# Two cross-attention layers, each followed by a routed mixture of experts

A Trainium2 kernel in raw Bass, and a series of changes to it. Each change is traced through the code, then its result is given.

The kernel runs two layers of cross-attention over 77 keys on 2048 tokens held in `x` as 16 tiles of 128, each layer followed by experts chosen by a router. Layer 0 sends every token to four of 32 experts and adds a shared expert; layer 1 sends it to one of eight. In each attention phase the four engines other than SP walk the same software-pipelined steps, `attention_steps`, with matmuls and transposes on the PE into `bank[0]` to `bank[7]`, layer norms, maxima and routing on the DVE, exponentials and copies on ACT, and subtraction and, in layer 1, gathers and scatters on the Pool. Token ids are scattered into `table_d`, and the planned rows are gathered back as `places` and turned into per-tile index columns. Counting semaphores order the engines inside a phase, and `phase_barrier` drains all five between phases.

## The inputs

The reference program's inputs, by name, type and shape:

~~~text
x: float32 [2, 1024, 256]
ctx_1024: float32 [2, 77, 256]
fside_1x1xSxS2_0: float32 [1, 1, 1024, 77]
mask_BxSxS2_if1: int32 [2, 1024, 77]
L0_xattn_Wq: float32 [256, 256]
L0_xattn_Wk: float32 [256, 256]
L0_xattn_Wv: float32 [256, 256]
L0_xattn_Wo: float32 [256, 256]
L0_ffn_router_w: float32 [32, 256]
L0_ffn_router_bias: float32 [32]
L0_ffn_gate_w: float32 [32, 128, 256]
L0_ffn_up_w: float32 [32, 128, 256]
L0_ffn_down_w: float32 [32, 256, 128]
L0_ffn_sgate_w: float32 [512, 256]
L0_ffn_sup_w: float32 [512, 256]
L0_ffn_sdown_w: float32 [256, 512]
L1_xattn_Wq: float32 [256, 256]
L1_xattn_bq: float32 [256]
L1_xattn_Wk: float32 [256, 256]
L1_xattn_bk: float32 [256]
L1_xattn_Wv: float32 [256, 256]
L1_xattn_bv: float32 [256]
L1_xattn_Wo: float32 [256, 256]
L1_xattn_bo: float32 [256]
L1_ffn_gate_w: float32 [8, 256]
L1_ffn_gate_b: float32 [8]
L1_ffn_expert_bias: float32 [8]
L1_ffn_w1: float32 [8, 256, 1024]
L1_ffn_b1: float32 [8, 1024]
L1_ffn_w2: float32 [8, 1024, 256]
L1_ffn_b2: float32 [8, 256]
~~~

## The kernel

This version passes the check below. Parts that the changes do not touch are left out, as marked.

~~~python
from contextlib import ExitStack
import concourse.bass as bass
import numpy as np
from concourse import mybir
F32 = mybir.dt.float32
BF16 = mybir.dt.bfloat16
I32 = mybir.dt.int32
U32 = mybir.dt.uint32
ALU = mybir.AluOpType
ACT = mybir.ActivationFunctionType
AX = mybir.AxisListType
P = 128
B, S, D = 2, 1024, 256
S2 = 77
N = B * S
NT = N // P
RK = 64
FIRST = 4
TB = S // P
KC = D // P
H, DH = 16, 16
HG = 4
NG = H // HG
PC = (H * S2 + P - 1) // P
LASTROWS = H * S2 - (PC - 1) * P
VC = DH + 1
E0, TOPK, F0 = 32, 4, 128
FS = 512
EP = E0 // (NT // 2)
E1, F1 = 8, 1024
FC1 = F1 // P
JT = N // P
# ... lines 33 to 36 left out
EPS = 1e-5
MASKED = -1e30
SKIP = 1 << 20
HEAD0 = [P * c // S2 for c in range(PC)]
def need(eng, sem, n):
    if not isinstance(n, int) or n > 0:
        eng.wait_ge(sem, n)
def landed(i, n, per=1):
    return 16 * per * (i // n + 1)
def turns(tiles, v, n=4):
    return (tiles - v + n - 1) // n
def build(nc, A):
    ctx = ExitStack()
    with ctx:
        def sb(name, shape, dt=F32):
            return ctx.enter_context(nc.sbuf_tensor(name, shape, dt))
        def sem(name):
            return ctx.enter_context(nc.semaphore(name))
        def cut(region, at, shape, dt=F32):
            n = int(np.prod(shape))
            words = n if dt in (F32, I32, U32) else (n + 1) // 2
            v = region[:, at:at + words]
            if dt != F32:
                v = v.bitcast(dt)
            if len(shape) > 1:
                names = "abcd"[:len(shape)]
                v = v.rearrange(f"p ({' '.join(names)}) -> p {' '.join(names)}",
                                **dict(zip(names, shape)))
            return v, at + words
        v_rows = [nc.dram_tensor(f"v_rows{l}", (B, H * S2, DH), F32).ap() for l in range(2)]
        table_d = [nc.dram_tensor(f"table{l}", (P * (c + 1), 1), I32).ap() for l, c in enumerate((ROWS0, ROWS1))]
        xn_d = [nc.dram_tensor(f"normed{l}", (N, D), F32).ap() for l in range(2)]
        x3_d = nc.dram_tensor("x3", (N, D), F32).ap()
        y_d = nc.dram_tensor("expert_out", (TILES0 * P, D), F32).ap()
        R1 = sb("R1", [P, KC * E0 * 2 * F0])
        R2 = sb("R2", [P, E1 * FC1 * D])
        X = sb("X", [P, NT * D])
        U = sb("U", [P, 11600])
# ... lines 75 to 101 left out
        k_sb, o2 = cut(U, o - 2 * TOPK * D, (B * S2,))
        zeros, o2 = cut(U, o2, (ROWS0,), I32)
        ctxT, o2 = cut(U, o2, (KC, B * S2))
        bv_b, o2 = cut(U, o2, (D,))
        assert o2 <= o - 632
        vf, o2 = cut(U, o - 632, (B * PC, DH))
        v_sb, o2 = cut(U, o2, (B, D))
        bo_row, o3 = cut(U, o, (D,))
        assert o3 <= 11600 and o2 <= 11600
        b2_b, o = cut(U, 0, (E1, D))
        b1_of = []
        for i in range(2):
            v, o = cut(U, o, (FC1,))
            b1_of.append(v)
        x3g, y1 = [], []
        for i in range(2):
            for lst in (x3g, y1):
                v, o = cut(U, o, (D,))
                lst.append(v)
        beside_b = o
        assert o + 2 * NT * E1 <= 11600
        hs = [None, None]
        o = temp_at
# ... lines 125 to 150 left out
        iota_e = sb("iota_e", [P, E0])
        part_id = sb("part_id", [P, 1])
        tok_id = sb("tok_id", [P, NT], I32)
        skip_id = sb("skip_id", [P, ROWS1], I32)
        mask_k = sb("mask_k", [P, HG])
        mask_v = sb("mask_v", [P, PC, 3])
        neg_half = sb("neg_half", [P, 1])
        bqk = sb("bqk", [P, 2, KC])
        bq4 = sb("bq4", [P, KC])
        b1T = sb("b1T", [P, E1, FC1])
        rw = [sb("rw0", [P, KC, E0]), sb("rw1", [P, KC, E1])]
        rb = [sb("rb0", [P, 1, E0]), sb("rb1", [P, 2, E1])]
        xn = [sb(f"xn{i}", [P, D]) for i in range(2)]
        xr = [sb(f"xr{i}", [P, D]) for i in range(2)]
        xT = sb("xT", [P, KC, P])
        xrT = sb("xrT", [P, KC, P])
        qz = sb("qz", [P, KC, 2, P])
        o_sb = sb("o_sb", [P, D])
        oT = sb("oT", [P, KC, P])
# ... lines 170 to 214 left out
        bank = [ctx.enter_context(nc.psum_tensor(f"bank{i}", [P, 512], F32)) for i in range(8)]
        phase_end = sem("phase_end")
        phases = [0]
        def phase_barrier(eng, k):
            eng.drain().then_inc(phase_end, 1)
            eng.wait_ge(phase_end, 5 * k)
# ... lines 221 to 240 left out
            def __init__(self, prefix, **turns):
                self.prefix, self.turns = prefix, turns
            def __missing__(self, name):
                n = self.turns.get(name)
                full = f"{self.prefix}_{name}"
                self[name] = [sem(f"{full}{i}") for i in range(n)] if n else sem(full)
                return self[name]
        KV = Sems("kv")
        AT, ATL = Sems("at"), [Sems(f"at{l}", gath=2) for l in range(2)]
        RT, RTL = Sems("rt", saved=2), [Sems("rt0", scat=2), Sems("rt1")]
        SH = Sems("sh", rows=4, gu_mm=2)
        EX = [Sems("ex0", gath=4, out=4), Sems("ex1", gath=4, gath3=2, out=4)]
# ... lines 253 to 266 left out
        def par(j, n=2):
            return (place[0] + j) % n
        def attention_steps(eng, step):
            steps(eng, step, -5, 4, 10, NT + 2, 2)
        def shared_steps(eng, step):
            steps(eng, step, -2, 4, NT - 4, NT - 1, 4)
        def experts0_steps(eng, step):
            steps(eng, step, -6, 4, PLAN0 - 8, TILES0 - 1, 4)
        def experts1_steps(eng, step):
            steps(eng, step, -5, 4, PLAN1 - 8, TILES1 - 1, 4)
        def load_expert(eng, regs, i, v, ne):
            eng.reg_load(regs[v], plan_e[0:1, bass.ds(i, 1)])
            return expert(eng, regs, v, ne)
# ... lines 280 to 285 left out
        def expert(eng, regs, v, ne):
            return eng.snap(regs[v], min_val=0, max_val=ne - 1)
        def wait_apart(eng, sem, n):
            eng.wait_ge(sem, n)
            if not isinstance(n, int):
                eng.sem_inc(waited_apart, 1)
        def on(t, j, tiles=NT):
            return not isinstance(t, int) or 0 <= t + j < tiles
# ... lines 294 to 306 left out
        def save_rows(sp, l, t, u):
            sp.wait_ge(RT["xn"], t + NT * l + 1)
            sp.dma_start(xn_d[l][bass.ds(t * P, P), :], xr[u][:, :]).then_inc(RT["saved"][u], 16)
        @block.sync
        def _(sp):
# ... lines 312 to 314 left out
            for name, dst in (("mask_k", mask_k), ("mask_v", mask_v), ("neg_half", neg_half), ("ident", ident),
                              ("iota_e", iota_e), ("part_id", part_id), ("tok_id", tok_id), ("skip_id", skip_id),
                              ("ones_row", ones_row)):
                sp.dma_start(dst[tuple(slice(None) for _ in dst.shape)], A[name]).then_inc(consts_in, 16)
            for name in ("Wq", "Wo"):
                sp.dma_start(attn_w[0][name], A[f"L0_{name}"]).then_inc(attn_in[0], 16)
            sp.dma_start(bias[0], A["bias0"]).then_inc(bias_in[0], 16)
            sp.dma_start(rw[0][:, :, :], A["rw0"]).then_inc(route_in[0], 16)
            sp.dma_start(rb[0][:, :, :], A["rb0"].partition_broadcast(P)).then_inc(route_in[0], 16)
            sp.wait_ge(zeros_set, 1)
            sp.dma_start(table_d[0][0:ROWS0 * P].rearrange("(p c) a -> p (c a)", p=P), zeros).then_inc(table_init, 16)
            sp.dma_start(table_d[0][ROWS0 * P:].rearrange("c a -> a c"), zeros[0:1, 0:P]).then_inc(table_init, 16)
            sp.wait_ge(consts_in, 16 * 9)
            sp.dma_start(table_d[1][0:ROWS1 * P].rearrange("(p c) a -> p (c a)", p=P),
                         skip_id[:, :]).then_inc(table_init, 16)
            sp.dma_start(table_d[1][ROWS1 * P:].rearrange("c a -> a c"), skip_id[0:1, :]).then_inc(table_init, 16)
            kv_values(sp, 0)
            sp.dma_start(sgu_w, A["sgu"]).then_inc(shared_in, 16)
            sp.dma_start(sdown_w, A["sdown"]).then_inc(shared_in, 16)
            for name in ("Wk", "Wv", "Wq", "Wo"):
                sp.dma_start(attn_w[1][name], A[f"L1_{name}"]).then_inc(attn_in[1], 16)
            sp.dma_start(b1T[:, :, :], A["b1"]).then_inc(b12_in, 16)
            sp.dma_start(bqk[:, :, :], A["bqk"]).then_inc(attn_in[1], 16)
            sp.dma_start(bv_b[0:S2, :], A["bv"].partition_broadcast(S2)).then_inc(attn_in[1], 16)
            sp.dma_start(bias[1].bitcast(I32), A["mask1"]).then_inc(bias_in[1], 16)
            sp.dma_start(rw[1][:, :, :], A["rw1"]).then_inc(route_in[1], 16)
            sp.dma_start(rb[1][:, :, :], A["rb1"].partition_broadcast(P)).then_inc(route_in[1], 16)
            with sp.Fori(0, NT // 2) as k:
                e = bass.ds(k * EP, EP)
                save_rows(sp, 0, 2 * k, 0)
                sp.dma_start(gu_w[:, :, e, :], A["gu"][:, :, e, :]).then_inc(experts0_in, 16)
# ... lines 346 to 358 left out
                    sp.dma_start(rows_in[u], xn_d[0][bass.ds(t * P, P), :]).then_inc(SH["rows"][u], 16)
            phase_barrier(sp, 2)
            def store(i):
                sp.wait_ge(EX[0]["y"], i + 1)
                sp.dma_start(y_d[bass.ds(i * P, P), :], y0[par(0, 4)]).then_inc(EX[0]["out"][par(0, 4)], 16)
            steps(sp, store, 0, 0, PLAN0 - 4, TILES0 - 1, 4)
            for u in range(4):
                sp.wait_ge(EX[0]["out"][u], 16 * turns(TILES0, u))
            phase_barrier(sp, 3)
            def save_x3(t):
                sp.wait_ge(AT["x"], NT + t + 1)
                sp.dma_start(x3_d[bass.ds(t * P, P), :],
                             x[:, bass.ds(t, 1), :].rearrange("p a n -> p (a n)")).then_inc(RTL[1]["x_saved"], 16)
            with sp.Fori(0, E1) as e:
                save_rows(sp, 1, 2 * e, 0)
                save_x3(2 * e)
                sp.dma_start(w1_w[:, :, bass.ds(e, 1), :], A["w1"][:, :, bass.ds(e, 1), :]).then_inc(w1_in, 16)
                save_rows(sp, 1, 2 * e + 1, 1)
                save_x3(2 * e + 1)
                sp.dma_start(w2_w[:, bass.ds(e, 1)], A["w2"][:, bass.ds(e, 1)]).then_inc(w2_in, 16)
            for u in range(2):
                sp.wait_ge(RT["saved"][u], 16 * NT)
            sp.wait_ge(RTL[1]["x_saved"], 16 * NT)
            phase_barrier(sp, 4)
            sp.dma_start(b2_b, A["b2"].partition_broadcast(P)).then_inc(b12_in, 16)
            phase_barrier(sp, 5)
            phase_barrier(sp, 6)
        def routing(pool, l):
            RL = RTL[l]
            if l == 0:
                pool.wait_ge(table_init, 64)
                pool.wait_ge(RT["slot"], 1)
                def step(t):
                    u = par(0)
                    need(pool, RL["scat"][u], 16 * TOPK * (t // 2))
                    pool.tensor_copy(tok_cur[u][:, :], tok_id[:, bass.ds(t, 1)]).then_inc(RL["cur"], 1)
                    pool.tensor_copy(slot_cur[u][:, :], slot[:, bass.ds(t * TOPK, TOPK)]).then_inc(RL["cur"], 1)
                    wait_apart(pool, RL["cur"], 2 * t + 2)
                    for j in range(TOPK):
                        pool.indirect_dma_start(
                            table_d[l], bass.IndirectOffsetOnAxis(slot_cur[u][:, j:j + 1], 0),
                            tok_cur[u][:, :], None).then_inc(RL["scat"][u], 16)
                steps(pool, step, 0, 2, NT, NT - 1, 2)
            if l == 0:
                for u in range(2):
                    pool.wait_ge(RL["scat"][u], 16 * TOPK * NT // 2)
            else:
                pool.wait_ge(RL["scattered"], 16 * NT)
            pool.wait_ge(RT["planned"], 8 * (l + 1))
            tiles = (PLAN0, PLAN1)[l]
            pool.indirect_dma_start(places[0:tiles, :], None, table_d[l].rearrange("(r p) a -> r (p a)", p=P),
                                    bass.IndirectOffsetOnAxis(plan_row[0:tiles, :], 0)).then_inc(RT["table"], 16)
        @block.gpsimd
        def _(pool):
            pool.memset(zeros, 0).then_inc(zeros_set, 1)
            pool.memset(qz[:, :, :, :], 0.0).then_inc(q_zero, 1)
            pool.memset(ones16[:, :], 1.0)
            tri_f = chosen[:, 0:2 * P // E0, :].rearrange("p t e -> p (t e)").bitcast(F32)
            pool.dma_start(tri_f, A["tri"]).then_inc(tri_in, 16)
            pool.wait_ge(tri_in, 16)
            nc.gpsimd.tensor_copy(tri[:, :], tri_f)
            def attention(l):
                T, TL = AT, ATL[l]
                def scatter(a):
                    pool.wait_ge(TL["slot"], a + 1)
                    pool.indirect_dma_start(
                        table_d[1], bass.IndirectOffsetOnAxis(slot[:, a:a + 1], 0),
                        tok_id[:, a:a + 1], None).then_inc(RTL[1]["scattered"], 16)
                def step(t):
                    n = t + NT * l
                    if on(t, -1):
                        pool.wait_ge(RT["ve"], n)
                        u = 2 + par(-1)
                        pool.tensor_tensor(rstd[:, u:u + 1], ve[:, u:u + 1], neg_half[:, :],
                                           ALU.pow).then_inc(RT["rstd"], 1)
                    if on(t, 3):
                        pool.wait_ge(T["ve"], n + 4)
                        u = par(3)
                        pool.tensor_tensor(rstd[:, u:u + 1], ve[:, u:u + 1], neg_half[:, :],
                                           ALU.pow).then_inc(T["rstd"], 1)
                    if l == 1 and isinstance(t, int) and t >= NT - 6:
                        for a in range(min(2 * (t - NT + 6), t - 4), min(2 * (t - NT + 7), t - 3)):
                            scatter(a)
                    if l == 1 and on(t, 5):
                        u = par(5)
                        need(pool, TL["x_comb"], t + 4)
                        pool.tensor_copy(slot_cur[u][:, :], slot[:, bass.ds((t + 5) * TOPK, TOPK)]).then_inc(
                            TL["slots"], 1)
                        wait_apart(pool, TL["slots"], t + 6)
                        for j in range(TOPK):
                            pool.indirect_dma_start(
                                yg[:, u * TOPK + j, :], None, y_d,
                                bass.IndirectOffsetOnAxis(slot_cur[u][:, j:j + 1], 0)).then_inc(TL["gath"][u], 16)
                    if on(t, 2):
                        u = par(2)
                        pool.wait_ge(T["mx"], 2 * n + 6)
                        s3 = sc[u].rearrange("p (h k) -> p h k", h=H)
                        pool.tensor_tensor(s3, s3, mx[u][:, :].unsqueeze(2).to_broadcast([P, H, S2]),
                                           ALU.subtract).then_inc(T["sub"], 1)
                attention_steps(pool, step)
                if l == 1:
                    scatter(NT - 1)
            pool.wait_ge(consts_in, 16 * 9)
            attention(0)
            phase_barrier(pool, 1)
            routing(pool, 0)
            phase_barrier(pool, 2)
            def rows_of_tile(i):
                u = par(0, 4)
                wait_apart(pool, EX[0]["idx"], i + 1)
                pool.indirect_dma_start(xg0[u], None, xn_d[0],
                                        bass.IndirectOffsetOnAxis(idx[u][:, :], 0)).then_inc(EX[0]["gath"][u], 16)
            steps(pool, rows_of_tile, 0, 0, PLAN0 - 4, TILES0 - 1, 4)
            phase_barrier(pool, 3)
# ... lines 473 to 477 left out
            def gather(dst, src, at, landed_on):
                pool.indirect_dma_start(dst, None, src, bass.IndirectOffsetOnAxis(at[:, :], 0),
                                        bounds_check=last_row, oob_is_err=False).then_inc(landed_on, 16)
            def rows(i, v):
                wait_apart(pool, X1["idx"], i + 1)
                gather(xg1[v], xn_d[1], idx[v], X1["gath"][v])
            def residual(i, u, v):
                wait_apart(pool, X1["idx_out"], i + 1)
                if not isinstance(i, int) or i > 1:
                    wait_apart(pool, X1["y2"], i - 1)
                gather(x3g[u], x3_d, idx_out[v], X1["gath3"][u])
            def results(i, u, v):
                wait_apart(pool, X1["y2"], i + 1)
                pool.indirect_dma_start(A["out"], bass.IndirectOffsetOnAxis(idx_out[v][:, :], 0), y1[u], None,
                                        bounds_check=last_row, oob_is_err=False).then_inc(X1["out"][v], 16)
            def step(s):
                if on(s, 5, TILES1):
                    rows(s + 5, par(5, 4))
                if on(s, 1, TILES1):
                    residual(s + 1, par(1), par(1, 4))
                if on(s, 0, TILES1):
                    results(s, par(0), par(0, 4))
# ... lines 500 to 504 left out
        def _(act):
# ... lines 506 to 508 left out
            def kv(l):
                K = KV
# ... lines 511 to 515 left out
            def attention(l):
                T, TL = AT, ATL[l]
                def transposed(n, g):
                    act.wait_ge(T["pt_mm"], 3 * n + g + 1)
                    act.activation(pT[:, 4 * g:4 * g + 4, :].rearrange("p c n -> p (c n)"), bank[5 + g][:, :],
                                   ACT.Copy).then_inc(T["pt"], 1)
                def step(t):
                    n = t + NT * l
                    if on(t, 0):
                        need(act, T["pv_mm"], n)
                        transposed(n, 0)
                    if on(t, 2):
                        act.wait_ge(T["xt_mm"], n + 3)
                        act.activation(xT[:, :, :].rearrange("p c n -> p (c n)"), bank[4][:, 0:D],
                                       ACT.Copy).then_inc(T["xt"], 1)
                    if on(t, 0):
                        transposed(n, 1)
                        act.wait_ge(T["pt_mm"], 3 * n + 3)
                        act.activation(pT[:, 8, :], bank[5][:, 0:P], ACT.Copy)
                        act.activation(pT[0:LASTROWS, 9, :], bank[5][0:LASTROWS, P:2 * P],
                                       ACT.Copy).then_inc(T["pt"], 1)
                    if on(t, 2):
                        act.wait_ge(T["q_mm"], n + 3)
                        for half in range(2):
                            r = slice(64 * half, 64 * half + 64)
                            if l == 0:
                                ins = act.activation(qz[r, :, half, :],
                                                     bank[4][r, 0:D].rearrange("p (c n) -> p c n", c=KC),
                                                     ACT.Copy, scale=DH ** -0.5)
                            else:
                                for c in range(KC):
                                    ins = act.activation(qz[r, c, half, :], bank[4][r, c * P:(c + 1) * P],
                                                         ACT.Identity, bias=bq4[r, c:c + 1], scale=DH ** -0.5)
                        ins.then_inc(T["q"], 1)
                    if on(t, 1):
                        u = par(1)
                        act.wait_ge(T["sub"], n + 2)
                        act.activation(sc[u], sc[u], ACT.Exp).then_inc(T["p"], 1)
                    if on(t, -1):
                        act.wait_ge(RT["xt_mm"], n)
                        act.activation(xrT[:, :, :].rearrange("p c n -> p (c n)"), bank[4][:, 0:D],
                                       ACT.Copy).then_inc(RT["xt"], 1)
                    if on(t, 0):
                        act.wait_ge(T["ot_mm"], n + 1)
                        act.activation(oT[:, :, :].rearrange("p c n -> p (c n)"), bank[7][:, 0:D],
                                       ACT.Copy).then_inc(T["ot"], 1)
                attention_steps(act, step)
# ... lines 563 to 567 left out
            def shared(t):
# ... lines 569 to 572 left out
                if on(t, 0):
                    act.wait_ge(SH["ht_mm"], t + 1)
                    need(act, SH["dn_mm"], t)
                    act.activation(hsT.rearrange("p c n -> p (c n)"), bank[5][:, :], ACT.Copy).then_inc(SH["ht"], 1)
                if on(t, 2):
                    act.wait_ge(SH["xt_mm"], t + 3)
# ... lines 579 to 583 left out
            def experts0(s):
# ... lines 585 to 589 left out
                if on(s, 1, TILES0):
                    act.wait_ge(X0["ht_mm"], s + 2)
                    act.activation(hT0[(u + 1) % 2], bank[4 + (u + 1) % 2][:, 0:P], ACT.Copy).then_inc(X0["ht"], 1)
                if on(s, 2, TILES0):
                    act.wait_ge(X0["h_mm"], s + 3)
# ... lines 595 to 599 left out
            phase_barrier(act, 5)
            X1 = EX[1]
            def experts1(s):
                u = par(0)
                if on(s, 0, TILES1):
                    for g in range(2):
                        act.wait_ge(X1["ht_mm"], 2 * s + g + 1)
                        if g == 0:
                            need(act, X1["dn_mm"], s)
                            act.wait_ge(X1["b1"], s + 1)
                        for c in range(4 * g, 4 * g + 4):
                            ins = act.activation(hT1[:, c, :], bank[5 + g][:, (c % 4) * P:(c % 4 + 1) * P], ACT.Relu,
                                                 bias=b1_of[u][:, c:c + 1])
                        ins.then_inc(X1["ht"], 1)
                if on(s, 2, TILES1):
                    act.wait_ge(X1["xt_mm"], s + 3)
                    act.activation(xgT1[u].rearrange("p c n -> p (c n)"), bank[0][:, 0:D],
                                   ACT.Copy).then_inc(X1["xt"], 1)
            experts1_steps(act, experts1)
            phase_barrier(act, 6)
        def batch(t, j):
            return (t + j) // TB
        @block.tensor
        def _(pe):
            pe.wait_ge(ctx_in, 16)
            def kv(l):
                K, W = KV, attn_w[l]
# ... lines 627 to 641 left out
            def attention(l):
                T, W = AT, attn_w[l]
# ... lines 644 to 654 left out
                def step(t):
                    n = t + NT * l
                    u = par(0)
                    if on(t, 0):
                        pe.wait_ge(T["p"], n + 1)
                        transpose_p(n, u, 0)
                    if l == 1 and on(t, -3):
                        TL = ATL[1]
                        if on(t, -2):
                            pe.wait_ge(RT["xt"], n - 1)
                        else:
                            pe.wait_ge(RT["lg"], NT * (l + 1))
                        pe.wait_ge(TL["chosen"], t - 2)
                        pe.matmul(bank[4][:, RK:RK + E1], tri[:, :], oh1[par(-3)], start=True, stop=False)
                        pe.wait_ge(TL["before"], t - 2)
                        pe.matmul(bank[4][:, RK:RK + E1], ones16[:, :], before1[:, bass.ds((t - 3) * E1, E1)],
                                  start=False, stop=True).then_inc(TL["rk_mm"], 1)
                    if on(t, -2):
                        R, ne = RT, (E0, E1)[l]
                        pe.wait_ge(R["xt"], n - 1)
                        for c in range(KC):
                            mm = pe.matmul(bank[4][:, 0:ne], xrT[:, c, :], rw[l][:, c, :], start=(c == 0),
                                           stop=(c == KC - 1))
                        mm.then_inc(R["lg_mm"], 1)
                    if on(t, -1):
                        pe.wait_ge(T["ot"], n)
# ... lines 681 to 686 left out
                    if on(t, 2):
                        v = par(2)
                        if on(t, -2):
                            pe.wait_ge(RT["lg"], n - 1)
                        pe.wait_ge(T["xn"], n + 3)
                        for c in range(KC):
# ... lines 693 to 776 left out
            def plan_experts(l):
                RL, tiles = RTL[l], (PLAN0, PLAN1)[l]
                pe.wait_ge(RT["planned"], 8 * (l + 1))
                pe.transpose(bank[7][0:1, 0:tiles], tile_e[0:tiles, :], ident[0:tiles, 0:tiles]).then_inc(
                    RT["turned"], 1)
            def plan_places(l):
                RL, tiles = RTL[l], (PLAN0, PLAN1)[l]
                pe.wait_ge(RT["places"], l + 1)
                pe.transpose(bank[5][:, 0:tiles], places_f[0:tiles, :], ident[0:tiles, 0:tiles]).then_inc(
                    RT["turned"], 1)
# ... lines 787 to 790 left out
                def hidden(a):
                    for c in range(KC):
                        mm = pe.matmul(bank[2 * v + a][:, :], xT[:, c, :], sgu_w[:, c, a * FS:(a + 1) * FS],
                                       start=(c == 0), stop=(c == KC - 1))
                    mm.then_inc(SH["gu_mm"][a], 1)
# ... lines 796 to 918 left out
        def _(dve):
            def tile_in_batch(t, j):
                return (t + j) % TB
            def column(dst, i, copied):
                dve.tensor_copy(dst[:, :], idx_all[:, bass.ds(i, 1)]).then_inc(copied, 1)
            def row_stats(R, u, t):
                dve.bn_stats(stat[:, u, :], x[:, bass.ds(t, 1), :].rearrange("p a n -> p (a n)")).then_inc(
                    R["stats"], 1)
            def mean_var(R, n, u):
                wait_apart(dve, R["stats"], 2 * n + 1)
                dve.bn_aggr(mv[:, u, :], stat[:, u, :]).then_inc(R["stats"], 1)
            def var_eps(R, n, u):
                dve.wait_ge(R["stats"], 2 * n + 2)
                dve.tensor_scalar(ve[:, u:u + 1], mv[:, u, 1:2], EPS, None, ALU.add).then_inc(R["ve"], 1)
            def layer_norm(R, dst, t, n, u):
                dve.wait_ge(R["rstd"], n + 1)
                dve.tensor_scalar(dst[:, :], x[:, bass.ds(t, 1), :].rearrange("p a n -> p (a n)"),
                                  mv[:, u, 0:1], rstd[:, u:u + 1], ALU.subtract, ALU.mult).then_inc(R["xn"], 1)
            def kv(l):
                K = KV
# ... lines 939 to 959 left out
            def values(l, lo, hi):
                K = KV
# ... lines 962 to 969 left out
            def attention(l):
                T, TL = AT, ATL[l]
                if l == 0:
                    dve.wait_ge(x_in, 16)
                if l == 1:
                    dve.wait_ge(bias_in[1], 16)
                    dve.wait_ge(route_in[1], 32)
                    dve.tensor_tensor(rb[1][:, 0, :], rb[1][:, 0, :], rb[1][:, 1, :], ALU.add).then_inc(
                        RTL[1]["bias"], 1)
                    dve.wait_ge(RTL[1]["bias"], 1)
                    dve.memset(before1[:, 0:E1], 0.0).then_inc(TL["before"], 1)
                def combine(t, j):
                    u = par(4) if j < 2 else par(3)
                    xt_ = x[:, bass.ds(t, 1), :].rearrange("p a n -> p (a n)")
                    if j == 0:
                        dve.wait_ge(TL["gath"][u], landed(t, 2, TOPK))
                    else:
                        dve.wait_ge(TL["summing"], 3 * t + j)
                    dve.scalar_tensor_tensor(
                        out=xt_, in0=yg[:, u * TOPK + j, :], scalar=wgt[:, bass.ds(t * TOPK + j, 1)],
                        in1=xt_, op0=ALU.mult, op1=ALU.add).then_inc(
                            TL["x_comb"] if j == TOPK - 1 else TL["summing"], 1)
                def maxima(n, u, g):
                    s3 = sc[u].rearrange("p (h k) -> p h k", h=H)
                    dve.wait_ge(T["copied"], 2 * n + g + 1)
                    dve.tensor_reduce(mx[u][:, 8 * g:8 * g + 8], s3[:, 8 * g:8 * g + 8, :], AX.X,
                                      ALU.max).then_inc(T["mx"], 1)
                def step(t):
# ... lines 998 to 1002 left out
                        dve.wait_ge(bias_in[0], 16)
                        dve.wait_ge(route_in[0], 32)
                    if l == 0 and isinstance(t, int) and t == -1:
                        values(0, 0, PC)
                    if l == 0 and isinstance(t, int) and t == 1:
                        values(0, PC, B * PC)
                    if l == 0 and isinstance(t, int) and t == FIRST - 4:
                        dve.wait_ge(x_rest_in, 16)
                    if l == 1 and on(t, -3):
                        if on(t, -2):
                            dve.wait_ge(RT["lg_mm"], m)
                        else:
                            dve.wait_ge(TL["rk_mm"], t - 2)
                        dve.tensor_tensor(ohr1, bank[4][:, RK:RK + E1], oh1[par(-3)], ALU.mult).then_inc(TL["ohr"], 1)
                    if on(t, -2):
                        dve.wait_ge(RT["lg_mm"], m)
                        dve.tensor_tensor(lg[:, 0:ne], bank[4][:, 0:ne], rb[l][:, 0, :], ALU.add).then_inc(RT["lg"], 1)
                    if on(t, 1):
                        maxima(n + 1, par(1), 1)
                    if on(t, -2):
                        wait_apart(dve, RT["lg"], m)
                        dve.max(m8[w][:, :], lg[:, 0:ne]).then_inc(RT["mx"], 1)
                    if l == 1 and on(t, -3):
                        dve.wait_ge(TL["ohr"], t - 2)
                        dve.tensor_reduce(rk[:, 0:1], ohr1, AX.X, ALU.add).then_inc(TL["rank"], 1)
                    if on(t, -1):
                        dve.wait_ge(T["wo_mm"], n)
                        dve.tensor_tensor(x[:, bass.ds(t - 1, 1), :].rearrange("p a n -> p (a n)"),
                                          bank[7][:, 0:D], x[:, bass.ds(t - 1, 1), :].rearrange("p a n -> p (a n)"),
                                          ALU.add).then_inc(T["x"], 1)
                    if l == 1 and on(t, 3):
                        combine(t + 3, 2)
                    if on(t, -2):
                        wait_apart(dve, RT["mx"], m)
                        dve.max_index(i8[w][:, :], m8[w][:, :], lg[:, 0:ne]).then_inc(RT["ix"], 1)
                    if l == 1 and on(t, 3):
                        combine(t + 3, 3)
# ... lines 1040 to 1042 left out
                    if on(t, 3):
                        if l == 1:
                            wait_apart(dve, TL["x_comb"], t + 4)
                        row_stats(T, par(3), t + 3)
                    if l == 0 and on(t, -2):
                        dve.tensor_scalar(wgt[:, bass.ds((t - 2) * TOPK, TOPK)], m8[w][:, 0:TOPK], m8[w][:, 0:1],
                                          None, ALU.subtract).then_inc(RT["below"], 1)
                    if on(t, -1):
                        mean_var(RT, n - 1, 2 + par(-1))
                    if on(t, 3):
                        mean_var(T, n + 3, par(3))
                    if l == 1 and on(t, -3):
                        dve.wait_ge(TL["rank"], t - 2)
                        dve.scalar_tensor_tensor(out=slot[:, bass.ds(t - 3, 1)], in0=ef[:, bass.ds(t - 3, 1)],
                                                 scalar=float(N), in1=rk[:, 0:1], op0=ALU.mult,
# ... lines 1058 to 1136 left out
            def plan(l, ne):
                RL, rows, tiles = RTL[l], (ROWS0, ROWS1)[l], (PLAN0, PLAN1)[l]
                planned = RT["planned"]
                dve.wait_ge(RT["c_mm"], l + 1)
                dve.tensor_scalar(cnt[:, 0:ne], bank[7][:, 0:ne], float(P - 1), None, ALU.add).then_inc(planned, 1)
                dve.wait_ge(planned, 8 * l + 1)
                dve.tensor_scalar(cnt[:, 0:ne], cnt[:, 0:ne], P.bit_length() - 1, None,
# ... lines 1144 to 1152 left out
                dve.wait_ge(planned, 8 * l + 5)
                dve.tensor_reduce(past, later[:, 0:ne], AX.X, ALU.add).then_inc(RT["routed"], 1)
                dve.tensor_tensor(later[:, 0:ne], later[:, 0:ne], cntf[:, 0:ne], ALU.mult).then_inc(RT["routed"], 1)
                dve.wait_ge(RT["routed"], 4 * l + 4)
                dve.tensor_reduce(tiles_past, later[:, 0:ne], AX.X, ALU.add).then_inc(RT["routed"], 1)
                dve.tensor_scalar(tile_e[:, :], past, float(ne - 1), None, ALU.min).then_inc(planned, 1)
                dve.wait_ge(RT["routed"], 4 * l + 5)
                dve.tensor_tensor(tiles_past, part_id[:, :], tiles_past, ALU.subtract).then_inc(RT["routed"], 1)
                dve.wait_ge(RT["routed"], 4 * l + 6)
                dve.scalar_tensor_tensor(out=tile_row, in0=past, scalar=float(JT),
                                         in1=tiles_past, op0=ALU.mult, op1=ALU.add).then_inc(planned, 1)
                dve.wait_ge(planned, 8 * l + 7)
                dve.tensor_scalar(plan_row[:, :], tile_row, float(rows), None, ALU.min).then_inc(planned, 1)
            def weights():
                w3 = wgt[:, :].rearrange("p (t j) -> p t j", t=NT)
                dve.wait_ge(RTL[0]["exp"], 1)
                dve.tensor_reduce(es, w3, AX.X, ALU.add).then_inc(RTL[0]["weighing"], 1)
                dve.wait_ge(RTL[0]["weighing"], 1)
                dve.reciprocal(er, es).then_inc(RTL[0]["weighing"], 1)
                dve.wait_ge(RTL[0]["weighing"], 2)
                dve.tensor_tensor(w3, w3, er.unsqueeze(2).to_broadcast([P, NT, TOPK]), ALU.mult)
            def plan_ends(l):
                RL, tiles = RTL[l], (PLAN0, PLAN1)[l]
                dve.wait_ge(RT["turned"], 2 * l + 1)
                dve.tensor_copy(plan_e[:, 0:tiles], bank[7][0:1, 0:tiles])
                dve.wait_ge(RT["table"], 16 * (l + 1))
                dve.tensor_copy(places_f[0:tiles, :], places[0:tiles, :]).then_inc(RT["places"], 1)
                dve.wait_ge(RT["turned"], 2 * (l + 1))
                dve.tensor_copy(idx_all[:, 0:tiles], bank[5][:, 0:tiles])
            route()
            def shared(t):
                if isinstance(t, int) and t == 2:
                    plan(0, E0)
                    weights()
                if on(t, 0):
                    dve.wait_ge(SH["dn_mm"], t + 1)
                    xt_ = x[:, bass.ds(t, 1), :].rearrange("p a n -> p (a n)")
                    dve.tensor_tensor(xt_, bank[6][:, 0:D], xt_, ALU.add).then_inc(SH["x"], 1)
            def shared_hidden(t):
                u = par(1)
                if on(t, 1):
                    dve.wait_ge(SH["th"], t + 2)
                    dve.scalar_tensor_tensor(out=hs[u], in0=th, scalar=1.0, in1=bank[2 * u][:, :],
                                             op0=ALU.add, op1=ALU.mult).then_inc(SH["act"], 1)
                    dve.wait_ge(SH["act"], t + 2)
                    dve.wait_ge(SH["gu_mm"][1], t + 2)
                    dve.scalar_tensor_tensor(out=hs[u], in0=hs[u], scalar=0.5, in1=bank[2 * u + 1][:, :],
                                             op0=ALU.mult, op1=ALU.mult).then_inc(SH["h"], 1)
            def shared_step(t):
                shared_hidden(t)
                shared(t)
# ... lines 1204 to 1207 left out
            def rows_of_results():
                RL = RTL[0]
                dve.tensor_tensor(shift[:, :], end[:, :], cntf[:, :], ALU.subtract).then_inc(RL["shifting"], 2)
                dve.wait_ge(RL["shifting"], 2)
                dve.scalar_tensor_tensor(out=shift[:, :], in0=iota_e[:, :], scalar=float(-JT), in1=shift[:, :],
                                         op0=ALU.mult, op1=ALU.add).then_inc(RL["shifting"], 1)
                dve.tensor_tensor(picked, iota_e[:, :].unsqueeze(1).to_broadcast([P, NT * TOPK, E0]),
                                  ef[:, :].unsqueeze(2).to_broadcast([P, NT * TOPK, E0]),
# ... lines 1216 to 1224 left out
            def experts0(s):
# ... lines 1226 to 1237 left out
                if on(s, 2, TILES0):
                    dve.wait_ge(X0["th"], s + 3)
                    dve.scalar_tensor_tensor(out=t0_[u], in0=th0[u], scalar=1.0, in1=bank[2 + u][:, 0:F0],
                                             op0=ALU.add, op1=ALU.mult).then_inc(X0["act"], 1)
                    dve.wait_ge(X0["act"], s + 3)
                    dve.scalar_tensor_tensor(out=h0[u], in0=t0_[u], scalar=0.5, in1=bank[2 + u][:, F0:2 * F0],
# ... lines 1244 to 1255 left out
            X1 = EX[1]
            dve.wait_ge(b12_in, 32)
            dve_experts = [dve.alloc_register(f"dve_expert{i}") for i in range(4)]
            def experts1(s):
                u = par(0)
                v = 1 - u
                if on(s, 5, TILES1):
                    need(dve, X1["xt_mm"], s + 2)
                    column(idx[par(5, 4)], s + 5, X1["idx"])
                if on(s, 1, TILES1):
                    need(dve, X1["out"][par(1, 4)], 16 * ((s + 1) // 4))
                    column(idx_out[par(1, 4)], s + 1, X1["idx_out"])
                if on(s, 1, TILES1):
                    e = load_expert(dve, dve_experts, s + 1, par(1, 4), E1)
                    need(dve, X1["ht"], 2 * (s - 1) + 2)
                    dve.tensor_copy(b1_of[v], b1T[:, bass.ds(e, 1), :].rearrange("p a n -> p (a n)")).then_inc(
                        X1["b1"], 1)
                    for a in range(2):
                        dve.wait_ge(X1["h_mm"], 2 * s + a + 3)
                        dve.tensor_copy(h1[v][:, a * 512:(a + 1) * 512], bank[1 + 2 * v + a][:, :]).then_inc(X1["h"], 1)
                if on(s, 0, TILES1):
                    e = expert(dve, dve_experts, par(0, 4), E1)
                    dve.wait_ge(X1["dn_mm"], s + 1)
                    need(dve, X1["out"][par(2, 4)], landed(s - 2, 4))
                    dve.tensor_tensor(y1[u], bank[7][:, 0:D], b2_b[:, bass.ds(e, 1), :].rearrange("p a n -> p (a n)"),
                                      ALU.add).then_inc(X1["y"], 1)
                    dve.wait_ge(X1["y"], s + 1)
                    dve.wait_ge(X1["gath3"][u], landed(s, 2))
                    dve.tensor_tensor(y1[u], y1[u], x3g[u], ALU.add).then_inc(X1["y2"], 1)
            experts1_steps(dve, experts1)
            phase_barrier(dve, 6)
def constants():
    p = np.arange(P)
    f = P * np.arange(PC)[None, :] + p[:, None]
    return {
# ... lines 1291 to 1296 left out
        "iota_e": np.tile(np.arange(E0, dtype=np.float32), (P, 1)),
        "part_id": p[:, None].astype(np.float32),
        "tok_id": (P * np.arange(NT)[None, :] + p[:, None]).astype(np.int32),
        "skip_id": np.tile((SKIP + p)[:, None], (1, ROWS1)).astype(np.int32),
        "ones_row": np.ones((1, P), np.float32),
    }
def rows_of(a, p=P):
    return a.reshape(-1, p, *a.shape[1:]).swapaxes(0, 1)
def kernel(**inputs):
# ... lines 1306 to 1319 left out
    arrays["rw0"] = rows_of(a["L0_ffn_router_w"].T)
    arrays["rb0"] = a["L0_ffn_router_bias"].reshape(1, 1, E0)
    arrays["rw1"] = rows_of(a["L1_ffn_gate_w"].T)
    arrays["rb1"] = np.stack([a["L1_ffn_gate_b"], a["L1_ffn_expert_bias"]])[None]
    arrays["gu"] = rows_of(np.concatenate([a["L0_ffn_gate_w"], a["L0_ffn_up_w"]], 1).transpose(2, 0, 1))
    arrays["down"] = a["L0_ffn_down_w"].transpose(2, 0, 1)
    arrays["sgu"] = rows_of(np.concatenate([a["L0_ffn_sgate_w"], a["L0_ffn_sup_w"]], 0).T)
    arrays["sdown"] = rows_of(a["L0_ffn_sdown_w"].T)
    arrays["w1"] = a["L1_ffn_w1"].reshape(E1, KC, P, F1).transpose(2, 1, 0, 3)
    arrays["b1"] = a["L1_ffn_b1"].reshape(E1, FC1, P).transpose(2, 0, 1)
    arrays["w2"] = a["L1_ffn_w2"].reshape(E1, FC1, P, D).transpose(2, 0, 1, 3)
    arrays["b2"] = a["L1_ffn_b2"].reshape(1, E1, D)
    arrays = {k: np.ascontiguousarray(v) for k, v in arrays.items()}
    nc = bacc.Bacc("TRN2", target_bir_lowering=False, num_devices=1)
    aps = {k: nc.dram_tensor(f"in_{k}", v.shape, mybir.dt.from_np(v.dtype), kind="ExternalInput").ap()
           for k, v in arrays.items()}
    aps["out"] = nc.dram_tensor("out", (N, D), F32, kind="ExternalOutput").ap()
    build(nc, aps)
    r = run_bass_kernel_spmd(nc, [{f"in_{k}": v for k, v in arrays.items()}], core_ids=[0])
    return r.results[0]["out"].reshape(B, S, D)
~~~

## The check

Each version is built for the chip and then run in the instruction-level simulator with its race detector on. The run must end, and the outputs must be finite and agree with the reference within bounds. A version can fail by a data race (a PSUM bank conflict among them), a semaphore race, a deadlock, NaN or inf, wrong values, a read of memory that it has not written, or a refusal by the build. The simulator fills memory that was never written with NaN and refuses most reads of bytes that still belong to an earlier tile.

## Change 1, to the kernel above

This one passes the check and is taken as given; a later change starts from it.

~~~diff
--- before.py
+++ after.py
@@ -108,11 +108,8 @@
         v_sb, o2 = cut(U, o2, (B, D))
         bo_row, o3 = cut(U, o, (D,))
         assert o3 <= 11600 and o2 <= 11600
-        b2_b, o = cut(U, 0, (E1, D))
-        b1_of = []
-        for i in range(2):
-            v, o = cut(U, o, (FC1,))
-            b1_of.append(v)
+        b1_b, o = cut(U, 0, (E1, F1))
+        b2_b, o = cut(U, o, (E1, D))
         x3g, y1 = [], []
         for i in range(2):
             for lst in (x3g, y1):
@@ -157,7 +154,6 @@
         neg_half = sb("neg_half", [P, 1])
         bqk = sb("bqk", [P, 2, KC])
         bq4 = sb("bq4", [P, KC])
-        b1T = sb("b1T", [P, E1, FC1])
         rw = [sb("rw0", [P, KC, E0]), sb("rw1", [P, KC, E1])]
         rb = [sb("rb0", [P, 1, E0]), sb("rb1", [P, 2, E1])]
         xn = [sb(f"xn{i}", [P, D]) for i in range(2)]
@@ -333,7 +329,6 @@
             sp.dma_start(sdown_w, A["sdown"]).then_inc(shared_in, 16)
             for name in ("Wk", "Wv", "Wq", "Wo"):
                 sp.dma_start(attn_w[1][name], A[f"L1_{name}"]).then_inc(attn_in[1], 16)
-            sp.dma_start(b1T[:, :, :], A["b1"]).then_inc(b12_in, 16)
             sp.dma_start(bqk[:, :, :], A["bqk"]).then_inc(attn_in[1], 16)
             sp.dma_start(bv_b[0:S2, :], A["bv"].partition_broadcast(S2)).then_inc(attn_in[1], 16)
             sp.dma_start(bias[1].bitcast(I32), A["mask1"]).then_inc(bias_in[1], 16)
@@ -365,22 +360,18 @@
             for u in range(4):
                 sp.wait_ge(EX[0]["out"][u], 16 * turns(TILES0, u))
             phase_barrier(sp, 3)
-            def save_x3(t):
-                sp.wait_ge(AT["x"], NT + t + 1)
-                sp.dma_start(x3_d[bass.ds(t * P, P), :],
-                             x[:, bass.ds(t, 1), :].rearrange("p a n -> p (a n)")).then_inc(RTL[1]["x_saved"], 16)
             with sp.Fori(0, E1) as e:
                 save_rows(sp, 1, 2 * e, 0)
-                save_x3(2 * e)
                 sp.dma_start(w1_w[:, :, bass.ds(e, 1), :], A["w1"][:, :, bass.ds(e, 1), :]).then_inc(w1_in, 16)
                 save_rows(sp, 1, 2 * e + 1, 1)
-                save_x3(2 * e + 1)
                 sp.dma_start(w2_w[:, bass.ds(e, 1)], A["w2"][:, bass.ds(e, 1)]).then_inc(w2_in, 16)
             for u in range(2):
                 sp.wait_ge(RT["saved"][u], 16 * NT)
-            sp.wait_ge(RTL[1]["x_saved"], 16 * NT)
             phase_barrier(sp, 4)
+            sp.dma_start(b1_b, A["b1"].partition_broadcast(P)).then_inc(b12_in, 16)
             sp.dma_start(b2_b, A["b2"].partition_broadcast(P)).then_inc(b12_in, 16)
+            sp.dma_start(x3_d.rearrange("(t p) d -> p t d", p=P), x).then_inc(RTL[1]["x_saved"], 16)
+            sp.wait_ge(RTL[1]["x_saved"], 16)
             phase_barrier(sp, 5)
             phase_barrier(sp, 6)
         def routing(pool, l):
@@ -606,11 +597,8 @@
                         act.wait_ge(X1["ht_mm"], 2 * s + g + 1)
                         if g == 0:
                             need(act, X1["dn_mm"], s)
-                            act.wait_ge(X1["b1"], s + 1)
-                        for c in range(4 * g, 4 * g + 4):
-                            ins = act.activation(hT1[:, c, :], bank[5 + g][:, (c % 4) * P:(c % 4 + 1) * P], ACT.Relu,
-                                                 bias=b1_of[u][:, c:c + 1])
-                        ins.then_inc(X1["ht"], 1)
+                        act.activation(hT1[:, 4 * g:4 * g + 4, :].rearrange("p c n -> p (c n)"), bank[5 + g][:, :],
+                                       ACT.Relu).then_inc(X1["ht"], 1)
                 if on(s, 2, TILES1):
                     act.wait_ge(X1["xt_mm"], s + 3)
                     act.activation(xgT1[u].rearrange("p c n -> p (c n)"), bank[0][:, 0:D],
@@ -1267,12 +1255,11 @@
                     column(idx_out[par(1, 4)], s + 1, X1["idx_out"])
                 if on(s, 1, TILES1):
                     e = load_expert(dve, dve_experts, s + 1, par(1, 4), E1)
-                    need(dve, X1["ht"], 2 * (s - 1) + 2)
-                    dve.tensor_copy(b1_of[v], b1T[:, bass.ds(e, 1), :].rearrange("p a n -> p (a n)")).then_inc(
-                        X1["b1"], 1)
                     for a in range(2):
                         dve.wait_ge(X1["h_mm"], 2 * s + a + 3)
-                        dve.tensor_copy(h1[v][:, a * 512:(a + 1) * 512], bank[1 + 2 * v + a][:, :]).then_inc(X1["h"], 1)
+                        dve.tensor_tensor(h1[v][:, a * 512:(a + 1) * 512], bank[1 + 2 * v + a][:, :],
+                                          b1_b[:, bass.ds(e, 1), a * 512:(a + 1) * 512].rearrange("p a n -> p (a n)"),
+                                          ALU.add).then_inc(X1["h"], 1)
                 if on(s, 0, TILES1):
                     e = expert(dve, dve_experts, par(0, 4), E1)
                     dve.wait_ge(X1["dn_mm"], s + 1)
@@ -1326,7 +1313,7 @@
     arrays["sgu"] = rows_of(np.concatenate([a["L0_ffn_sgate_w"], a["L0_ffn_sup_w"]], 0).T)
     arrays["sdown"] = rows_of(a["L0_ffn_sdown_w"].T)
     arrays["w1"] = a["L1_ffn_w1"].reshape(E1, KC, P, F1).transpose(2, 1, 0, 3)
-    arrays["b1"] = a["L1_ffn_b1"].reshape(E1, FC1, P).transpose(2, 0, 1)
+    arrays["b1"] = a["L1_ffn_b1"].reshape(1, E1, F1)
     arrays["w2"] = a["L1_ffn_w2"].reshape(E1, FC1, P, D).transpose(2, 0, 1, 3)
     arrays["b2"] = a["L1_ffn_b2"].reshape(1, E1, D)
     arrays = {k: np.ascontiguousarray(v) for k, v in arrays.items()}
~~~

## Change 2, to the kernel above

~~~diff
--- before.py
+++ after.py
@@ -662,8 +662,6 @@
                         TL = ATL[1]
                         if on(t, -2):
                             pe.wait_ge(RT["xt"], n - 1)
-                        else:
-                            pe.wait_ge(RT["lg"], NT * (l + 1))
                         pe.wait_ge(TL["chosen"], t - 2)
                         pe.matmul(bank[4][:, RK:RK + E1], tri[:, :], oh1[par(-3)], start=True, stop=False)
                         pe.wait_ge(TL["before"], t - 2)
~~~

The change removes the PE's wait on `RT["lg"]` before the rank matmuls in the step that has no logits matmul. Two things are to be checked: whether the wait on `TL["chosen"]` puts these matmuls behind the DVE's last read of `bank[4]` into `lg`, and whether the DVE's previous `ohr1` read of `bank[4]` has finished before they overwrite its columns.

With NT = 16, `on(t, -3)` holds without `on(t, -2)` only at t = 18, so only the rank matmuls of tile 15 lose the wait. Their operand `oh1[par(-3)]` is the one-hot of tile 15's expert, and `pe.wait_ge(TL["chosen"], t - 2)` still asks for 16 choices. In step 17 the DVE reads `bank[4][:, 0:ne]` into `lg` and increments `RT["lg"]`; it then passes `wait_apart(dve, RT["lg"], m)` before `dve.max` and a wait on `RT["mx"]` before `dve.max_index`. Tile 15 has no choice until those have run on its logits. A sixteenth `chosen` therefore already carries the thirty-second `lg`, and the `bank[4]` read is over.

The previous `ohr1` read, for tile 14, stands in step 17 ahead of that `lg` read, in a queue that the Trainium skill's PSUM page calls strict FIFO. It increments `TL["ohr"]` on completion, and the DVE passes `dve.wait_ge(TL["ohr"], t - 2)`, for 15, before the `max_index` of tile 15. Columns 64 to 71 are thus read before the sixteenth choice lets the PE overwrite them.

Verdict: it passes the check.

Result: the version passed the check.

## Change 3, on top of change 1

~~~diff
--- before.py
+++ after.py
@@ -410,11 +410,6 @@
             nc.gpsimd.tensor_copy(tri[:, :], tri_f)
             def attention(l):
                 T, TL = AT, ATL[l]
-                def scatter(a):
-                    pool.wait_ge(TL["slot"], a + 1)
-                    pool.indirect_dma_start(
-                        table_d[1], bass.IndirectOffsetOnAxis(slot[:, a:a + 1], 0),
-                        tok_id[:, a:a + 1], None).then_inc(RTL[1]["scattered"], 16)
                 def step(t):
                     n = t + NT * l
                     if on(t, -1):
@@ -427,9 +422,6 @@
                         u = par(3)
                         pool.tensor_tensor(rstd[:, u:u + 1], ve[:, u:u + 1], neg_half[:, :],
                                            ALU.pow).then_inc(T["rstd"], 1)
-                    if l == 1 and isinstance(t, int) and t >= NT - 6:
-                        for a in range(min(2 * (t - NT + 6), t - 4), min(2 * (t - NT + 7), t - 3)):
-                            scatter(a)
                     if l == 1 and on(t, 5):
                         u = par(5)
                         need(pool, TL["x_comb"], t + 4)
@@ -446,6 +438,15 @@
                         s3 = sc[u].rearrange("p (h k) -> p h k", h=H)
                         pool.tensor_tensor(s3, s3, mx[u][:, :].unsqueeze(2).to_broadcast([P, H, S2]),
                                            ALU.subtract).then_inc(T["sub"], 1)
+                    if l == 1 and isinstance(t, int) and t > NT - 6:
+                        lo, hi = (min(3 * a, t - 3) for a in (t - NT + 5, t - NT + 6))
+                        for a in range(lo, hi):
+                            scatter(a)
+                def scatter(a):
+                    pool.wait_ge(TL["slot"], a + 1)
+                    pool.indirect_dma_start(
+                        table_d[1], bass.IndirectOffsetOnAxis(slot[:, a:a + 1], 0),
+                        tok_id[:, a:a + 1], None).then_inc(RTL[1]["scattered"], 16)
                 attention_steps(pool, step)
                 if l == 1:
                     scatter(NT - 1)
~~~

The change moves the layer-1 `scatter` calls to the end of the Pool's attention step and issues up to three per step under new bounds. Two things are to be checked: whether the ranges `lo` to `hi` over the steps, with `scatter(NT - 1)`, cover every tile exactly once, and whether each wait on `TL["slot"]` can be met without work that the Pool has yet to issue.

The new loop runs for t from 11 to 18, with `lo` = min(3(t − 11), t − 3) and `hi` = min(3(t − 10), t − 3). Step 11 gives 0 to 3, step 12 gives 3 to 6, step 13 gives 6 to 9, and step 14 gives 9 to min(12, 11) = 11. At step 15 both bounds are 12; at 16, 17 and 18 both are 13, 14 and 15. These ranges are empty, so the loop scatters tiles 0 to 10, and `scatter(NT - 1)` adds tile 15. Tiles 11 to 14 are never scattered.

A scatter in step t has a at most t − 4, and the DVE writes `slot[:, bass.ds(t - 3, 1)]` in step t, so the count asked for comes from an earlier step. The Pool has issued all of those steps, and these waits are met.

Twelve scatters add 12 × 16 = 192 to `RTL[1]["scattered"]`, while `pool.wait_ge(RL["scattered"], 16 * NT)` needs 256. The Pool stops there and never issues layer 1's gather of `places`. `RT["table"]` stays at layer 0's 16 against the 32 in `plan_ends`, so `RT["places"]` never reaches the 2 in `plan_places`. Barrier 5 needs 25 and lacks the Pool's increment; nothing can move.

Verdict: it deadlocks.

Result: the version deadlocked.

~~~text
DeadlockException: Deadlock detected!
simulate(): machine quiescent with 9 timeline(s) still parked — deadlock:
  The program has branches, so an instruction said to be still to come may never run.
  Core 0: PL is stuck at I-955 (EventSemaphore, just before kernel.py:400): rt1_scattered (Sem163) is 192 and must be >= 256. Everything found on this core that adds to it has run; PL I-951 (DMACopy, kernel.py:447) is the last in program order.
  Core 0: DVE is stuck at I-9198 (TensorCopy, kernel.py:1168): rt_table (Sem152) is 16 and must be >= 32. PL I-958 (DMACopy, kernel.py:400) would add 16, but comes 2 instructions after I-955, where PL is stuck.
[cut]
~~~

## Change 4, to the kernel above

~~~diff
--- before.py
+++ after.py
@@ -1326,7 +1326,7 @@
     arrays["sgu"] = rows_of(np.concatenate([a["L0_ffn_sgate_w"], a["L0_ffn_sup_w"]], 0).T)
     arrays["sdown"] = rows_of(a["L0_ffn_sdown_w"].T)
     arrays["w1"] = a["L1_ffn_w1"].reshape(E1, KC, P, F1).transpose(2, 1, 0, 3)
-    arrays["b1"] = a["L1_ffn_b1"].reshape(E1, FC1, P).transpose(2, 0, 1)
+    arrays["b1"] = a["L1_ffn_b1"].reshape(1, E1, F1)
     arrays["w2"] = a["L1_ffn_w2"].reshape(E1, FC1, P, D).transpose(2, 0, 1, 3)
     arrays["b2"] = a["L1_ffn_b2"].reshape(1, E1, D)
     arrays = {k: np.ascontiguousarray(v) for k, v in arrays.items()}
~~~

The change has the host pass `b1` as a (1, E1, F1) array, while the kernel still loads it into `b1T` of shape [P, E1, FC1]. Two things are to be checked: whether the DMA from `A["b1"]` into `b1T` has matching shapes on both sides, and whether `b1T` holds on each partition the biases that the Relu reads through `b1_of`.

`b1T` is [P, E1, FC1], 128 × 8 × 8 = 8192 words over the partitions, 64 on each. `A["b1"]` is now (1, 8, 1024), also 8192 elements and contiguous. The element counts match, so `sp.dma_start(b1T[:, :, :], A["b1"])` moves everything in memory order and `b12_in` gets its 16; the DVE's wait for 32 is met.

In that order `b1T[p, e, c]` receives element 64p + 8e + c of the array, which is expert p // 16, unit 64(p % 16) + 8e + c. The DVE copies `b1T[:, bass.ds(e, 1), :]` into `b1_of[v]`, and ACT applies `bias=b1_of[u][:, c:c + 1]` to chunk c of the transposed hidden tile. There partition p holds unit 128c + p of expert e, so that unit's bias has to stand at `b1T[p, e, c]`.

Partition 0, expert 0, chunk 1 instead holds unit 1 where unit 128 is needed. Partition 1, expert 0, chunk 0 holds unit 64 where unit 1 is needed. Partitions 16 to 31 hold expert 1's biases for every e. The Relu works on wrong sums, and its finite but wrong results pass through `w2` into `out`.

Verdict: it gives wrong values.

Result: the version gave wrong values.

~~~text
output 0 (2, 1024, 256): relative error 7.629e-02 (under 2e-2 is asked for); farthest at (0, 891, 99): 0.22987373173236847 for 0.8720333576202393
~~~

## Change 5, on top of change 2

~~~diff
--- before.py
+++ after.py
@@ -662,6 +662,8 @@
                         TL = ATL[1]
                         if on(t, -2):
                             pe.wait_ge(RT["xt"], n - 1)
+                        else:
+                            pe.wait_ge(RT["lg"], NT * (l + 1))
                         pe.wait_ge(TL["chosen"], t - 2)
                         pe.matmul(bank[4][:, RK:RK + E1], tri[:, :], oh1[par(-3)], start=True, stop=False)
                         pe.wait_ge(TL["before"], t - 2)
@@ -1007,10 +1009,7 @@
                     if l == 0 and isinstance(t, int) and t == FIRST - 4:
                         dve.wait_ge(x_rest_in, 16)
                     if l == 1 and on(t, -3):
-                        if on(t, -2):
-                            dve.wait_ge(RT["lg_mm"], m)
-                        else:
-                            dve.wait_ge(TL["rk_mm"], t - 2)
+                        dve.wait_ge(TL["rk_mm"], t - 2)
                         dve.tensor_tensor(ohr1, bank[4][:, RK:RK + E1], oh1[par(-3)], ALU.mult).then_inc(TL["ohr"], 1)
                     if on(t, -2):
                         dve.wait_ge(RT["lg_mm"], m)
@@ -1173,7 +1172,7 @@
                 RL, tiles = RTL[l], (PLAN0, PLAN1)[l]
                 dve.wait_ge(RT["turned"], 2 * l + 1)
                 dve.tensor_copy(plan_e[:, 0:tiles], bank[7][0:1, 0:tiles])
-                dve.wait_ge(RT["table"], 16 * (l + 1))
+                dve.wait_ge(RT["table"], 14 * l + 6)
                 dve.tensor_copy(places_f[0:tiles, :], places[0:tiles, :]).then_inc(RT["places"], 1)
                 dve.wait_ge(RT["turned"], 2 * (l + 1))
                 dve.tensor_copy(idx_all[:, 0:tiles], bank[5][:, 0:tiles])
~~~

The change restores the PE's wait on `RT["lg"]`, makes the DVE's `ohr1` read wait only on `TL["rk_mm"]`, and sets the `RT["table"]` threshold to `14 * l + 6`. Two things are to be checked: whether the `ohr1` read of `bank[4]` stays apart from the PE's logits matmuls there, and whether the new threshold means that all of `places` has landed before `places_f` is copied.

In steps 3 to 17 of layer 1 the PE writes the ranks to columns 64 to 71 of `bank[4]`, increments `TL["rk_mm"]`, and goes on to the logits matmuls in columns 0 to 7. Its wait between them, `RT["xt"]` at n − 1, was already passed before the ranks. The DVE's `ohr1` read now needs only `rk_mm`, so it can overlap those matmuls. The Trainium skill's PSUM page counts a TensorE write and a VectorE read of one bank and quadrant as a collision, disjoint columns included. This is a fault, but it lies in layer 1, after barrier 3.

Layer 0 meets another first. `routing(pool, 0)`, before barrier 2, gathers `places` with one indirect DMA that adds 16 to `RT["table"]`. The DVE's threshold `14 * l + 6` is 6 there, and 20, which is 16 + 4, in layer 1. The skill's DMA page states that a DMA issued from GpSimd gets +1 from each of 16 engines and that only the full 16 means all data landed. At 6, ten engines may still be writing while `places_f` is copied from `places`. The wait can be met part-way through its DMA, a race on the semaphore.

Verdict: it fails with a semaphore race.

Result: the version failed with a semaphore race.

~~~text
SemaphoreRace: DVE (I-8056) waits for semaphore $153 rt_table >= 6, which can be met part-way through Pool (I-568) (incremented it to 16): on hardware the wait may pass before all of it has landed.
~~~
